# A change to a kernel

A Trainium2 kernel in raw Bass. Each change is traced through the code before it is run; then its result is given, and at the end why.

## The inputs

The reference program's inputs, by name, type and shape:

~~~text
L0_attn_x: float32 [2, 2048, 128]
L0_attn_wq: float32 [128, 128]
L0_attn_bq: float32 [128]
L0_attn_wk: float32 [128, 128]
L0_attn_bk: float32 [128]
L0_attn_wv: float32 [128, 128]
L0_attn_bv: float32 [128]
L0_ffn_router_w: float32 [128, 8]
L0_ffn_router_b: float32 [8]
L0_ffn_expert_w: float32 [8, 128, 128]
L0_ffn_expert_b: float32 [8, 128]
L1_attn_ln1_g: float32 [128]
L1_attn_ln1_b: float32 [128]
L1_attn_ln2_g: float32 [128]
L1_attn_ln2_b: float32 [128]
L1_attn_rms_in_w: float32 [128]
L1_attn_Wq: float32 [128, 128]
L1_attn_Wk: float32 [128, 128]
L1_attn_Wv: float32 [128, 256]
L1_attn_conv_q_w: float32 [128, 4]
L1_attn_conv_k_w: float32 [128, 4]
L1_attn_conv_v_w: float32 [256, 4]
L1_attn_Wa: float32 [128, 4]
L1_attn_dt_bias: float32 [4]
L1_attn_A_log: float32 [4]
L1_attn_Wb: float32 [128, 4]
L1_attn_Wg: float32 [128, 256]
L1_attn_o_norm_w: float32 [64]
L1_attn_Wo: float32 [256, 128]
L1_attn_W2: float32 [128, 128]
L1_attn_b2: float32 [128]
L1_ffn_gate_w: float32 [128, 8]
L1_ffn_gate_b: float32 [8]
L1_ffn_w1: float32 [8, 128, 512]
L1_ffn_b1: float32 [8, 512]
L1_ffn_w2: float32 [8, 512, 128]
L1_ffn_b2: float32 [8, 128]
~~~

## The kernel

This version passes the check below. Parts that the changes do not touch are left out, as marked.

~~~python
import concourse.bass as bass
from concourse import mybir
from contextlib import ExitStack
F32 = mybir.dt.float32
F32R = mybir.dt.float32r
ALU = mybir.AluOpType
ACT = mybir.ActivationFunctionType
AX = mybir.AxisListType
P = 128
B, S, D = 2, 2048, 128
TILES = B * S // P
GT = 4
# ... lines 13 to 18 left out
def wait_alone(eng, passed, sem, value):
    eng.wait_ge(sem, value)
    eng.sem_inc(passed, 1)
# ... lines 22 to 40 left out
class Chain:
    def __init__(self, eng, sem, passed=None):
        self.eng, self.sem, self.base, self.n, self.outer = eng, sem, 0, 0, []
        self.passed = passed
    def turn(self, i, per):
        self.outer.append((self.base, self.n, per))
        self.base, self.n = self.base + self.n + i * per, 0
# ... lines 48 to 62 left out
        ins = pe_nc.tensor.matmul(out, a, b, start=(start and n == 0), stop=(stop and n == 2),
                                  skip_group_check=skip)
# ... lines 65 to 68 left out
        self.nc, self.X, self.ident, self.psum, self.banks, self.passed = nc, X, ident, psum, banks, passed
# ... lines 70 to 98 left out
    def vector_normalize(self, dve, g, par, first=False):
# ... lines 100 to 120 left out
        self.nc, self.X, self.ident, self.psum, self.banks, self.passed = nc, X, ident, psum, banks, passed
# ... lines 122 to 150 left out
    def vector_normalize(self, dve, g, par, first=False):
# ... lines 152 to 169 left out
class Router(WholeFront):
    def __init__(self, ctx, sem, nc, name, X, ident, psum, W, router_w, router_b, biases=False):
# ... lines 172 to 190 left out
    def flat(self, t, g):
        return t[:, bass.ds(g, 1), :].rearrange("p o d -> p (o d)")
    def each(self, ap):
        return ap.unsqueeze(2).to_broadcast([P, TILES, E])
    def vector_front(self, dve, chain):
        nc = self.nc
        def low(g, par):
            dve.wait_ge(self.high_ready, g + 1)
            nc.vector.tensor_tensor(self.flat(self.xl, g), self.psum[:, self.banks[par], :],
                                    self.flat(self.xh, g).bitcast(F32), ALU.subtract).then_inc(self.low_ready, 1)
        def add_bias(g, par):
            dve.wait_ge(self.logits_ready, g + 1)
            nc.vector.tensor_tensor(
                self.lg[:, bass.ts(g, GT), :],
                self.psum[:, self.LOGITS[par], 0:GT * E].rearrange("p (t e) -> p t e", e=E),
                self.router_b.unsqueeze(1).to_broadcast([P, GT, E]), ALU.add).then_inc(self.logits_used, 1)
        self.vector_stats(dve, chain)
        self.vector_normalize(dve, 0, 0, first=True)
        self.vector_normalize(dve, 1, 1, first=True)
# ... lines 210 to 277 left out
    def scalar_exp(self, act):
        act.wait_ge(self.shifted_ready, 1)
        self.nc.scalar.activation(self.ex[:], self.ex[:], ACT.Exp).then_inc(self.exp_ready, 1)
# ... lines 281 to 286 left out
        def logits(g, par, first=False):
# ... lines 288 to 297 left out
        for par in range(2):
# ... lines 299 to 326 left out
def first_mixture(nc, name, X, ident, psum, W, A):
    with ExitStack() as ctx:
# ... lines 329 to 335 left out
        dve_chain = sem("dve_chain")
        staged, experts_ready, side_ready, pairs_ready, total_ready, x_ready, added = (
            sem("staged"), sem("experts_ready"), sem("side_ready"), sem("pairs_ready"), sem("total_ready"),
# ... lines 339 to 343 left out
        with nc.Block() as block:
            @block.vector
            def _(dve):
                chain = Chain(dve, dve_chain, W.passed)
                def combine(g, n):
                    last = {}
                    for e in range(E // 2):
                        for k in (n, n + 1):
                            if e == 0:
                                dve.wait_ge(experts_ready, g * GT + k + 1)
                            else:
                                dve.wait_ge(dve_chain, last[k])
# ... lines 356 to 408 left out
            def _(act):
                def stage(g, par):
                    nc.scalar.activation(sh[:, par, :], ro.flat(ro.xh, g), ACT.Copy)
                    nc.scalar.activation(sl[:, par, :], ro.flat(ro.xl, g), ACT.Copy).then_inc(staged, 1)
# ... lines 413 to 442 left out
            def _(pe):
# ... lines 444 to 454 left out
                pe.wait_ge(staged, 1)
# ... lines 456 to 461 left out
                pe.wait_ge(staged, 2)
                for k in range(GT):
                    experts(1, 1, k)
                with pe.Fori(1, GROUPS // 2) as j:
                    for par in range(2):
                        pe.wait_ge(staged, j * 2 + par + 1)
# ... lines 468 to 473 left out
def attention(nc, name, X, ident, neg_half, psum, W):
# ... lines 475 to 477 left out
    with ExitStack() as ctx:
# ... lines 479 to 491 left out
        dve_chain = sem("dve_chain")
# ... lines 493 to 496 left out
        staged, scores_ready, nbias_ready, exp_ready = (
            sem("staged"), sem("scores_ready"), sem("nbias_ready"), sem("exp_ready"))
        pt_ready, pT_even, pT_odd, out_ready, x_done = (
            sem("pt_ready"), sem("pT_even"), sem("pT_odd"), sem("out_ready"), sem("x_done"))
        with nc.Block() as block:
# ... lines 502 to 570 left out
            def _(pool):
                def stage(i, par):
                    cols = bass.ts(i, P)
                    nc.gpsimd.tensor_copy(qsh[:, par, :], qh[:, cols])
                    nc.gpsimd.tensor_copy(qsl[:, par, :], ql[:, cols]).then_inc(staged, 1)
# ... lines 576 to 586 left out
            def _(act):
                def parts(g, par):
                    act.wait_ge(fr.xt_ready, g + 1)
                    nc.scalar.activation(xT[:, par, :], psum[:, XB[par], :], ACT.Copy).then_inc(xT_ready, 1)
                    nc.scalar.activation(xh[:, par, :], psum[:, XB[par], :], ACT.Copy).then_inc(high_ready, 1)
# ... lines 592 to 605 left out
                def even(i, c):
                    act.wait_ge(pt_ready, i * NC + c + 1)
                    nc.scalar.activation(pT[:, c, :], psum[:, TB[c % 2], :], ACT.Copy).then_inc(pT_even, 1)
# ... lines 609 to 630 left out
            def _(pe):
# ... lines 632 to 645 left out
                def scores(i, par, b, c, first=False):
                    if c == 0:
                        pe.wait_ge(staged, i + 1)
# ... lines 649 to 653 left out
                def turn(i, c):
                    pe.wait_ge(exp_ready, i * NC + c + 1)
                    if c >= 2:
                        pe.wait_ge(pT_odd if c % 2 else pT_even, i * 2 + 1)
                    for k in range(4):
                        cols = slice((c * 4 + k) * P, (c * 4 + k + 1) * P)
                        ins = nc.tensor.transpose(psum[:, TB[c % 2], k * P:(k + 1) * P], prob[:, cols], ident[:])
                    ins.then_inc(pt_ready, 1)
# ... lines 662 to 705 left out
def second_mixture(nc, name, X, ident, psum, W, A):
    with ExitStack() as ctx:
# ... lines 708 to 711 left out
        flat = ro.flat
# ... lines 713 to 728 left out
        with nc.Block() as block:
            @block.vector
            def _(dve):
                dve_chain = sem("dve_chain")
# ... lines 733 to 737 left out
                def combine(e, g, par, half, q):
# ... lines 739 to 744 left out
                    nc.vector.tensor_tensor(flat(total, g), flat(total, g), weighted[:], ALU.add).then_inc(total_ready, 1)
# ... lines 746 to 804 left out
            def _(act):
                def high(e, par):
                    nc.scalar.activation(w1h[:, par, :], flat(w1, e), ACT.Copy).then_inc(w_high, 1)
                    nc.scalar.activation(w2h[:, par, :], flat(w2, e), ACT.Copy).then_inc(w_high, 1)
                def hidden(e, g, par):
# ... lines 810 to 814 left out
                    def part(c):
                        act.wait_ge(hf_ready, n * FC + c + 1)
                        nc.scalar.activation(hh[:, par, c, :], hf[:, c, :], ACT.Copy).then_inc(hh_ready, 1)
# ... lines 818 to 896 left out
H, KD, VD = 4, 32, 64
KEY, VAL = H * KD, H * VD
# ... lines 899 to 903 left out
        ins = nc.vector.bn_stats(stats[:, t, :], src[:, t, :])
    chain.link_alone(ins)
    for t in range(GT):
        ins = nc.vector.bn_aggr(mv[:, t, :], stats[:, t, :])
    return ins
def inverse_root(nc, pool, passed, sem, count, out, src, tmp, scale, eps, power):
    nc.gpsimd.tensor_scalar(tmp, src, scale, eps, ALU.mult, ALU.add).then_inc(sem, 1)
    wait_alone(pool, passed, sem, count + 1)
    nc.gpsimd.tensor_tensor(out, tmp, power, ALU.pow).then_inc(sem, 1)
def delta_inputs(nc, X, ident, neg_half, psum, W, M):
    with ExitStack() as ctx:
# ... lines 915 to 941 left out
        with nc.Block() as block:
            @block.vector
            def _(dve):
# ... lines 945 to 950 left out
                def convolve(g, par, pair):
                    last = {}
                    for i in range(1, CONV):
                        for c in pair:
                            if i == 1:
                                dve.wait_ge(acc0_ready, g * 4 + c + 1)
                            else:
                                dve.wait_ge(dve_chain, last[c])
# ... lines 959 to 1107 left out
            def _(act):
                a_ = nc.scalar
# ... lines 1110 to 1116 left out
                def turned(g):
                    act.wait_ge(ht_ready, g + 1)
                    a_.activation(hT[:], psum[:, TB, :], ACT.Copy, scale=M.rmsw[:]).then_inc(hT_ready, 1)
                def projected(g, par, c):
# ... lines 1121 to 1123 left out
                    a_.activation(cv[:, par, c, CONV - 1:], psum[:, PROJ[c % 2], :], ACT.Copy).then_inc(cv_ready, 1)
                def tanh(g, par, c, prev=True):
# ... lines 1126 to 1128 left out
                    a_.activation(th[:, c, :], acc[:, par, c, :], ACT.Tanh, scale=0.5).then_inc(th_ready, 1)
                def gate_tanh(g, prev=True):
                    for n in range(2):
# ... lines 1132 to 1134 left out
                        a_.activation(sg[:, 2 * n:2 * n + 2, :], psum[:, GATE[n], :].rearrange("p (t v) -> p t v", v=VAL),
                                      ACT.Tanh, scale=0.5).then_inc(sg_ready, 1)
                def squares(g, prev=True):
# ... lines 1138 to 1141 left out
                    a_.activation(sq2[:, 1, :], psum[:, NAT + 1, :], ACT.Square).then_inc(sq2_ready, 1)
# ... lines 1143 to 1199 left out
            def _(pe):
                def turn(g):
                    pe.wait_ge(h_ready, g + 1)
                    for t in range(GT):
                        ins = nc.tensor.transpose(psum[:, TB, t * P:(t + 1) * P], h[:, t, :], ident[:])
                    ins.then_inc(ht_ready, 1)
# ... lines 1206 to 1251 left out
def delta_decays(nc, psum, M):
    with ExitStack() as ctx:
        sb = lambda n, s, dt=F32: ctx.enter_context(nc.sbuf_tensor(f"dec_{n}", s, dt))
        sem = Semaphores(ctx, nc, "dec")
# ... lines 1256 to 1259 left out
        dve_chain, act_ready, na_ready, pe_ready, g_ready, tot_ready = (
            sem(n) for n in ("dve_chain", "act_ready", "na_ready", "pe_ready", "g_ready", "tot_ready"))
        flat = lambda t: t[:].rearrange("p t h -> p (t h)")
        def bc(ap):
            return ap.unsqueeze(1).to_broadcast([P, TILES, H])
        with nc.Block() as block:
            @block.vector
            def _(dve):
# ... lines 1268 to 1288 left out
                ch.link(v.tensor_tensor(tmp[:], tot[:], bc(M.hmask[:]), ALU.mult))
                ch.link(v.tensor_reduce(M.dec[:], tmp[:], AX.X, ALU.add))
            @block.scalar
            def _(act):
                act.wait_ge(na_ready, 1)
                nc.scalar.activation(u[:], na[:], ACT.Exp).then_inc(act_ready, 1)
                nc.scalar.activation(expA[:], M.alog[:], ACT.Exp).then_inc(act_ready, 1)
                nc.scalar.activation(tmp[:], M.ab[:, :, H:2 * H], ACT.Tanh, scale=0.5).then_inc(act_ready, 1)
                for n, dst in enumerate((M.gam, M.kap, tot)):
                    act.wait_ge(pe_ready, n + 1)
                    nc.scalar.activation(flat(dst), psum[:, n, 0:NQ], ACT.Exp).then_inc(tot_ready, 1)
            @block.tensor
            def _(pe):
                pe.wait_ge(g_ready, 1)
                for n, mask in enumerate((M.upto, M.after, M.ones)):
                    nc.tensor.matmul(psum[:, n, 0:NQ], mask[:], flat(M.g), start=True, stop=True)\
                        .then_inc(pe_ready, 1)
U = B * H
STEPS = TILES // B
LEVELS = 5
def delta_scan(nc, ident, psum, M):
    with ExitStack() as ctx:
        sb = lambda n, s, dt=F32: ctx.enter_context(nc.sbuf_tensor(f"sc_{n}", s, dt))
        sem = Semaphores(ctx, nc, "sc")
        ks, qs, kb, qg = (sb(n, [P, B, KEY]) for n in ("ks", "qs", "kb", "qg"))
        kt = sb("kt", [P, 2, B, KEY])
        R = sb("R", [P, B, H, VD + KD])
        gL = sb("gL", [P, B, H, P])
        km = sb("km", [P, B, H, P])
        T3 = sb("T3", [P, 2, B, 3, P])
        dec, caus = sb("decays", [P, B, H, P]), sb("causal", [P, B, H, P])
        Lt, At = sb("Lt", [P, B, H, P]), sb("At", [P, 2, B, H, P])
        T, TT, X = sb("T", [P, B, H, 32]), sb("TT", [P, B, H, 32]), sb("X", [P, B, H, 32])
        T64 = sb("T64", [64, B, H, 64])
        X2, X3 = sb("X2", [P, B, H, 32]), sb("X3", [P, B, H, 64])
        TTf = sb("TTf", [P, B, H, P])
# ... lines 1325 to 1335 stand in the diff
        BATCHES = range(B)
        def nth(i, bb):
            return i * B + bb + 1
        def tile(t, i, bb):
            return t[:, bass.ds(bb * STEPS + i, 1), :].rearrange("p o d -> p (o d)")
        def heads(ap, k):
            return ap.rearrange("p (h k) -> p h k", k=k)
        def each(t, i, bb, k):
            return tile(t, i, bb).unsqueeze(2).to_broadcast([P, H, k])
        def all_heads(ap):
            return ap.unsqueeze(1).to_broadcast([P, H, 32])
        def bank(bb, n, w, at=0):
# ... lines 1348 to 1350 left out
        def flat(ap):
            return ap.rearrange("p a b -> p (a b)")
        with nc.Block() as block:
            @block.gpsimd
            def _(pool):
                g_ = nc.gpsimd
                def prep(i, par, first=False):
                    for bb in BATCHES:
                        g_.tensor_tensor(gL[:, bb], M.upto[:].unsqueeze(1).to_broadcast([P, H, P]),
                                         each(M.g, i, bb, P), ALU.mult).then_inc(gl_ready, 1)
                        if not first:
                            wait_alone(pool, M.passed, scaled_r, nth(i, bb) - B)
                        g_.tensor_tensor(heads(kb[:, bb], KD), heads(tile(M.k, i, bb), KD), each(M.beta, i, bb, KD), ALU.mult)
                        g_.tensor_tensor(heads(qg[:, bb], KD), heads(tile(M.q, i, bb), KD), each(M.gam, i, bb, KD), ALU.mult)\
                            .then_inc(scaled, 1)
                    for bb in BATCHES:
                        if not first:
                            wait_alone(pool, M.passed, at_ready, nth(i, bb) - B)
                        wait_alone(pool, M.passed, dec_ready, nth(i, bb))
                        g_.affine_select(caus[:, bb], dec[:, bb], [[0, H], [1, P]], ALU.is_ge, 0.0,
                                         base=0, channel_multiplier=-1).then_inc(caus_ready, 1)
# ... lines 1372 to 1378 stand in the diff
                            .then_inc(scaled_r, 1)
                g_.memset(TTf[:], 0.0).then_inc(zeroed, 1)
                g_.memset(T64[:], 0.0).then_inc(zeroed, 1)
                g_.memset(Sd[:], 0.0).then_inc(zeroed, 1)
                pool.wait_ge(zeroed, 3)
                prep(0, 0, first=True)
                with pool.Fori(0, STEPS // 2 - 1) as j:
                    prep(j * 2 + 1, 1)
                    prep(j * 2 + 2, 0)
                prep(STEPS - 1, 1)
            @block.scalar
            def _(act):
                a_ = nc.scalar
                def stage(i):
# ... lines 1393 to 1406 stand in the diff
                        outputs(i - 1)
                    for bb in BATCHES:
                        act.wait_ge(T_ready, (i * LEVELS + LEVELS - 1) * B + bb + 1)
                        for n in range(4):
                            a_.activation(TTf[rows(n), bb, :, rows(n)], TT[rows(n), bb], ACT.Copy)
                        for n in range(2):
                            ins = a_.activation(T64[rows(n), bb, :, rows(n)], T[rows(n), bb], ACT.Copy)
                        ins.then_inc(diag_ready, 1)
                        act.wait_ge(x2_ready, nth(i, bb))
                        a_.activation(X2[96:128, bb], bank(bb, 0, 32)[96:128], ACT.Copy).then_inc(X2b_ready, 1)
                    for bb in BATCHES:
                        act.wait_ge(y2_ready, nth(i, bb))
                        a_.activation(T64[32:64, bb, :, 0:32], bank(bb, 1, 32)[32:64], ACT.Copy, scale=-1.0)\
                            .then_inc(T64_ready, 1)
# ... lines 1421 to 1426 stand in the diff
                    for bb in BATCHES:
                        act.wait_ge(uw_ready, nth(i, bb))
                        a_.activation(Wn[:, bb], bank(bb, 0, VD + KD)[:, :, VD:], ACT.Copy).then_inc(Wn_ready, 1)
                    for bb in BATCHES:
                        act.wait_ge(wt_ready, nth(i, bb))
                        a_.activation(WT[:, par, bb], psum[:, bb * 4 + 1, 0:P], ACT.Copy).then_inc(WT_ready, 1)
                def outputs(i):
                    for bb in BATCHES:
# ... lines 1435 to 1440 stand in the diff
                    prep(j * 2 + 2, 0, ahead=True, before=True)
                prep(STEPS - 1, 1, ahead=False, before=True)
                outputs(STEPS - 1)
            @block.vector
            def _(dve):
                v = nc.vector
                ch = Chain(dve, dve_chain, M.passed)
# ... lines 1448 to 1454 left out
                def delta(i, par):
                    for bb in BATCHES:
                        dve.wait_ge(ws_ready, nth(i, bb))
                        v.tensor_tensor(Dl[:, bb], flat(Us[:, par, bb]), psum[:, bb * 4 + 2, 0:VAL], ALU.subtract)\
                            .then_inc(delta_ready, 1)
                def state(i):
                    for bb in BATCHES:
                        dve.wait_ge(s_ready, nth(i, bb))
                        ins = v.tensor_tensor(St[:, bb], psum[:, bb * 4 + 2, VAL:2 * VAL], M.bmask[:], ALU.mult)
                        ch.mark(ins)
                    dve.wait_ge(ch.sem, ch.base + ch.n)
# ... lines 1466 to 1474 stand in the diff
                            src = psum[:, bb * 4 + half, :].rearrange("p (u k) -> p u k", u=2)
                            ins = v.tensor_tensor(Lt[:, bb, 2 * half:2 * half + 2, :], src[:, :, 0:P],
                                                  dec[:, bb, 2 * half:2 * half + 2, :], ALU.mult)
# ... lines 1478 to 1489 stand in the diff
                            ins = v.tensor_tensor(X[rows(n), bb], Lt[rows(n), bb, :, rows(n)],
                                                  M.pairs[rows(n)].unsqueeze(1).to_broadcast([32, H, 32]), ALU.mult)
                        ch.mark(ins)
                    dve.wait_ge(ch.sem, ch.base + ch.n)
                    for bb in BATCHES:
# ... lines 1495 to 1497 left out
                    for bb in BATCHES:
                        v.transpose(T[:, bb], TT[:, bb]).then_inc(T_ready, 1)
                    for l in range(1, LEVELS):
                        for bb in BATCHES:
                            inverse(i, l, bb)
                        for bb in BATCHES:
                            update(i, l, bb)
                        if l == 1 and not first:
                            state(i - 1)
                    for bb in BATCHES:
                        dve.wait_ge(x2_ready, nth(i, bb))
                        v.tensor_copy(X2[32:64, bb], bank(bb, 0, 32)[32:64]).then_inc(X2_ready, 1)
                    for bb in BATCHES:
                        dve.wait_ge(y2_ready, nth(i, bb))
                        v.tensor_scalar(TTf[0:32, bb, :, 32:64], bank(bb, 1, 32, 256)[0:32], -1.0, None, ALU.mult)\
                            .then_inc(TTd_ready, 1)
# ... lines 1514 to 1519 stand in the diff
                    dve.wait_ge(Us_ready, nth(i, B - 1))
                PER = 2 * B + (LEVELS - 1) * B
# ... lines 1522 to 1534 stand in the diff
            def _(pe):
                mm = nc.tensor.matmul
                alone = lambda s, n: wait_alone(pe, M.passed, s, n)
                def blocks(bb, out_bank, left, right):
                    for u in range(H):
                        for n in range(4):
                            ins = mm(bank(bb, out_bank, 32)[rows(n), u, :], left(u, rows(n)), right(u, rows(n)),
                                     start=True, stop=True)
                    return ins
                def recur_a(i, par):
                    for bb in BATCHES:
                        pe.wait_ge(WT_ready, nth(i, bb))
                        pe.wait_ge(S_ready, nth(i, bb))
                        mm(psum[:, bb * 4 + 2, 0:VAL], WT[:, par, bb, :], Sd[:, bb, :], start=True, stop=True)\
                            .then_inc(ws_ready, 1)
                        pe.wait_ge(o_used, nth(i, bb))
                        mm(psum[:, bb * 4 + 3, 0:VAL], T3[:, par, bb, 2, :], Sd[:, bb, :], start=True, stop=False,
                           skip_group_check=True)
                def recur_b(i, par):
                    for bb in BATCHES:
                        pe.wait_ge(delta_ready, nth(i, bb))
                        mm(psum[:, bb * 4 + 2, VAL:2 * VAL], kt[:, par, bb, :], Dl[:, bb, :], start=True, stop=True)\
                            .then_inc(s_ready, 1)
                        for h in range(H):
# ... lines 1559 to 1586 stand in the diff
                            if l == 1:
                                alone(at_ready, nth(i, bb))
                            alone(T_ready, (i * LEVELS + l - 1) * B + bb + 1)
                            blocks(bb, 0, lambda u, r: Lt[r, bb, u, r], lambda u, r: T[r, bb, u, :]).then_inc(x_ready, 1)
                        for bb in BATCHES:
                            alone(X_ready, (i * (LEVELS - 1) + l - 1) * B + bb + 1)
                            blocks(bb, 1, lambda u, r: TT[r, bb, u, :], lambda u, r: X[r, bb, u, :]).then_inc(y_ready, 1)
                    for bb in BATCHES:
                        alone(T_ready, (i * LEVELS + LEVELS - 1) * B + bb + 1)
                        for u in range(H):
                            for n in (0, 2):
                                ins = mm(bank(bb, 0, 32)[rows(n + 1), u, :], Lt[rows(n), bb, u, rows(n + 1)], T[rows(n), bb, u, :],
                                         start=True, stop=True)
                        ins.then_inc(x2_ready, 1)
                    for bb in BATCHES:
                        alone(X2_ready, nth(i, bb))
                        alone(X2b_ready, nth(i, bb))
                        for u in range(H):
                            mm(bank(bb, 1, 32)[32:64, u, :], TT[32:64, bb, u, :], X2[32:64, bb, u, :], start=True, stop=True)
                        for u in range(H):
                            for n in (0, 2):
                                ins = mm(bank(bb, 1, 32, 256)[rows(n), u, :], X2[rows(n + 1), bb, u, :],
                                         TT[rows(n + 1), bb, u, :], start=True, stop=True)
                        ins.then_inc(y2_ready, 1)
                    for bb in BATCHES:
                        for s in (T64_ready, diag_ready, TTa_ready, TTd_ready):
                            alone(s, nth(i, bb))
                        for u in range(H):
# ... lines 1615 to 1620 stand in the diff
                            ins = mm(bank(bb, 1, 64)[0:64, u, :], X3[64:128, bb, u, :], TTf[64:128, bb, u, 64:128],
                                     start=True, stop=True)
                        ins.then_inc(y3_ready, 1)
                    for bb in BATCHES:
                        pe.wait_ge(TTf_ready, nth(i, bb))
                        pe.wait_ge(scaled_r, nth(i, bb))
                        for u in range(H):
                            ins = mm(bank(bb, 0, VD + KD)[:, u, :], TTf[:, bb, u, :], R[:, bb, u, :], start=True, stop=True)
                        ins.then_inc(uw_ready, 1)
                    for bb in BATCHES:
# ... lines 1631 to 1641 stand in the diff
    with ExitStack() as ctx:
        sb = lambda n, s, dt=F32: ctx.enter_context(nc.sbuf_tensor(f"out_{n}", s, dt))
        sem = Semaphores(ctx, nc, "out")
# ... lines 1645 to 1651 left out
        dve_chain, consts = sem("dve_chain"), sem("consts")
# ... lines 1653 to 1657 left out
        def tiles4(ap):
            return ap.unsqueeze(1).to_broadcast([P, GT, D])
# ... lines 1660 to 1663 left out
        with nc.Block() as block:
            @block.vector
            def _(dve):
                v = nc.vector
                ch = Chain(dve, dve_chain, W.passed)
# ... lines 1669 to 1671 left out
                def weigh(g, par, first=False):
# ... lines 1673 to 1675 left out
                    ch.link(v.tensor_tensor(by_head(o1[:]), by_head(M.v[:, bass.ts(g, GT), :]),
                                            r[:, par, :].unsqueeze(2).to_broadcast([P, GT * H, VD]), ALU.mult))
# ... lines 1678 to 1777 left out
            def _(act):
# ... lines 1779 to 1782 left out
                def turned(g):
                    act.wait_ge(ot_ready, g + 1)
                    nc.scalar.activation(oT[:], psum[:, OT[0]:OT[1] + 1, :], ACT.Copy).then_inc(oT_ready, 1)
                def step(g, ahead=2):
# ... lines 1787 to 1791 left out
                    nc.scalar.activation(hT[:], psum[:, HT, :], ACT.Copy).then_inc(hT_ready, 1)
# ... lines 1793 to 1802 left out
            def _(pe):
                def turn(g):
                    pe.wait_ge(o1_ready, g + 1)
                    for n in range(2):
                        for t in range(GT):
                            ins = nc.tensor.transpose(psum[:, OT[n], t * P:(t + 1) * P], o1[:, t, n * P:(n + 1) * P], ident[:])
                    ins.then_inc(ot_ready, 1)
# ... lines 1810 to 1846 left out
        M = Holder()
        M.passed = W.passed
        M.mv, M.rstd = sb("mean_var", [P, TILES, 2]), sb("rstd", [P, TILES])
        M.q, M.k = sb("q", [P, TILES, KEY]), sb("k", [P, TILES, KEY])
        M.v, M.gate = sb("v", [P, TILES, VAL]), sb("gate", [P, TILES, VAL])
        M.ab = sb("ab", [P, TILES, 2 * H])
        M.g, M.beta, M.gam, M.kap = (sb(n, [P, TILES, H]) for n in ("g", "beta", "gam", "kap"))
        M.dec = sb("dec", [P, TILES])
        M.wq, M.wk, M.wv, M.wg = sb("wq", [P, KEY]), sb("wk", [P, KEY]), sb("wv", [P, VAL]), sb("wg", [P, VAL])
        M.wab, M.wo, M.w2 = sb("wab", [P, 2 * H]), sb("wo", [P, 2, D]), sb("w2", [P, D])
        M.ln1g, M.ln1b, M.ln2g, M.ln2b, M.b2 = (sb(n, [P, D]) for n in ("ln1g", "ln1b", "ln2g", "ln2b", "b2"))
        M.rmsw, M.convw, M.onw = sb("rmsw", [P, 1]), sb("convw", [P, 4, CONV]), sb("onw", [P, VD])
        M.dtb, M.alog = sb("dtb", [P, H]), sb("alog", [P, H])
        consts = sb("masks", [P, MASK_COLS])
        M.upto, M.after, M.ones = (consts[:, n * P:(n + 1) * P] for n in range(3))
        M.bmask, M.hmask = consts[:, 384:640], consts[:, 640:644]
        M.eye32, M.level = consts[:, 644:676], consts[:, 676:836].rearrange("p (l k) -> p l k", k=32)
        M.pairs = consts[:, 836:868]
        a = lambda n: A[f"L1_attn_{n}"]
        row = lambda n: a(n).partition_broadcast(P)
        M.loads = [
            (M.wq[:], a("Wq")), (M.wk[:], a("Wk")), (M.wv[:], a("Wv")), (M.wg[:], a("Wg")),
            (M.wab[:, 0:H], a("Wa")), (M.wab[:, H:], a("Wb")), (M.wo[:], a("Wo").rearrange("(n p) d -> p n d", p=P)),
            (M.w2[:], a("W2")), (M.ln1g[:], row("ln1_g")), (M.ln1b[:], row("ln1_b")), (M.ln2g[:], row("ln2_g")),
            (M.ln2b[:], row("ln2_b")), (M.b2[:], row("b2")), (M.rmsw[:], a("rms_in_w").unsqueeze(1)),
            (M.convw[:, 0, :], a("conv_q_w")), (M.convw[:, 1, :], a("conv_k_w")),
# ... lines 1873 to 1875 left out
        M.n_loads = len(M.loads)
# ... lines 1877 to 1881 left out
def masks():
    import numpy as np
    r, c = np.arange(P)[:, None], np.arange(P)[None, :]
    upto, after, ones = r <= c, r > c, np.ones((P, P))
    bmask = (r // KD) == (np.arange(VAL)[None, :] // VD)
    hmask = (r // KD) == np.arange(H)[None, :]
# ... lines 1888 to 1892 left out
def build(nc, A, out, phases=(0,1,2,3,4,5)):
    ctx = ExitStack()
    with ctx:
# ... lines 1896 to 1898 left out
        ident = sb("ident", [P, P])
        neg_half = sb("neg_half", [P, GT])
        psum = ctx.enter_context(nc.psum_tensor("psum", [P, 8, 512], F32))
        W = Holder()
        W.passed = sem("passed")
# ... lines 1904 to 1920 left out
        with (nc.sbuf_tensor("ew", [P, E * D], F32) as ew, nc.sbuf_tensor("wraw", [P, 3, D], F32) as wraw,
              nc.sbuf_tensor("b1raw", [E * FC, P], F32) as b1raw, nc.sbuf_tensor("b2raw", [E, D], F32) as b2raw, nc.Block() as block):
            @block.sync
            def _(sp):
# ... lines 1925 to 1930 left out
                sp.dma_start(W.bq[:], A["L0_attn_bq"].unsqueeze(1)).then_inc(w_loaded, 16)
                sp.dma_start(W.bk[:], A["L0_attn_bk"].unsqueeze(1)).then_inc(w_loaded, 16)
# ... lines 1933 to 1949 left out
            def _(act):
                act.wait_ge(w_loaded, 208)
                nc.scalar.activation(W.ewh[:], ew[:], ACT.Copy).then_inc(w_high, 1)
# ... lines 1953 to 1956 left out
                for n, h in enumerate((W.wqh, W.wkh, W.wv)):
                    nc.scalar.activation(h[:], psum[:, 0, n * D:(n + 1) * D], ACT.Copy).then_inc(w_high, 1)
# ... lines 1959 to 2017 left out
~~~

## The check

Each version is built for the chip and then run in the instruction-level simulator with its race detector on. The run must end, and the outputs must be finite and agree with the reference within bounds. A version can fail by a data race, a semaphore race, a deadlock, NaN or inf, wrong values, a read of memory that it has not written, or a refusal by the build. The simulator fills memory that was never written with NaN and refuses most reads of bytes that still belong to an earlier tile.

## Change 1, to the kernel above

~~~diff
--- before.py
+++ after.py
@@ -1325,11 +1325,11 @@
         Us, Wn, WT = sb("Us", [P, 2, B, H, VD]), sb("Wn", [P, B, H, KD]), sb("WT", [P, 2, B, P])
         Dl = sb("delta", [P, B, VAL])
         Sd, St = sb("state", [P, B, VAL]), sb("state_new", [P, B, VAL])
-        (dve_chain, staged, scaled, scaled_r, gl_ready, t4_ready, T4_ready, seg_ready, dec_ready, caus_ready, kk_ready,
+        (dve_chain, staged, scaled, scaled_r, gl_ready, t4_ready, km_ready, T3_ready, seg_ready, dec_ready, caus_ready, kk_ready,
          lt_ready, at_ready, x_ready, X_ready, y_ready, T_ready, x2_ready, X2_ready, X2b_ready, y2_ready, diag_ready,
          T64_ready, TTa_ready, TTd_ready, x3_ready, X3_ready, y3_ready, TTf_ready, uw_ready, Us_ready, Wn_ready,
          wt_ready, WT_ready, ws_ready, delta_ready, o_ready, o_used, s_ready, S_ready, zeroed) = (sem(n) for n in (
-            "dve_chain staged scaled scaled_r gl_ready t4_ready T4_ready seg_ready dec_ready caus_ready kk_ready "
+            "dve_chain staged scaled scaled_r gl_ready t4_ready km_ready T3_ready seg_ready dec_ready caus_ready kk_ready "
             "lt_ready at_ready x_ready X_ready y_ready T_ready x2_ready X2_ready X2b_ready y2_ready diag_ready "
             "T64_ready TTa_ready TTd_ready x3_ready X3_ready y3_ready TTf_ready uw_ready Us_ready Wn_ready "
             "wt_ready WT_ready ws_ready delta_ready o_ready o_used s_ready S_ready zeroed").split())
@@ -1372,7 +1372,7 @@
                     for bb in BATCHES:
                         if not first:
                             wait_alone(pool, M.passed, uw_ready, nth(i, bb) - B)
-                            wait_alone(pool, M.passed, o_used, nth(i, bb) - 1)
+                            wait_alone(pool, M.passed, o_used, nth(i, bb) - 2)
                         g_.tensor_tensor(heads(kt[:, par, bb], KD), heads(tile(M.k, i, bb), KD), each(M.kap, i, bb, KD), ALU.mult)
                         g_.tensor_tensor(R[:, bb, :, 0:VD], heads(tile(M.v, i, bb), VD), each(M.beta, i, bb, VD), ALU.mult)
                         g_.tensor_tensor(R[:, bb, :, VD:], heads(kb[:, bb], KD), each(M.gam, i, bb, KD), ALU.mult)\
@@ -1393,14 +1393,12 @@
                     for bb in BATCHES:
                         a_.activation(ks[:, bb], tile(M.k, i, bb), ACT.Copy)
                         a_.activation(qs[:, bb], tile(M.q, i, bb), ACT.Copy).then_inc(staged, 1)
+                def decays(i, par, bb):
+                    act.wait_ge(seg_ready, nth(i, bb))
+                    a_.activation(flat(dec[:, bb]), psum[:, bb * 4 + 3, :], ACT.Exp).then_inc(dec_ready, 1)
+                    act.wait_ge(km_ready, nth(i, bb))
+                    a_.activation(flat(T3[:, par, bb]), psum[:, bb * 4 + 2, P:], ACT.Copy).then_inc(T3_ready, 1)
                 def prep(i, par, ahead, before):
-                    for bb in BATCHES:
-                        act.wait_ge(t4_ready, nth(i, bb))
-                        for h in range(H):
-                            a_.activation(km[:, bb, h], psum[:, bb * 4, 0:P], ACT.Copy, scale=M.hmask[:, h:h + 1])
-                        a_.activation(flat(T3[:, par, bb]), psum[:, bb * 4, P:], ACT.Copy).then_inc(T4_ready, 1)
-                        act.wait_ge(seg_ready, nth(i, bb))
-                        a_.activation(flat(dec[:, bb]), psum[:, bb * 4 + 1, :], ACT.Exp).then_inc(dec_ready, 1)
                     if ahead:
                         stage(i + 1)
                     if before:
@@ -1421,6 +1419,8 @@
                         a_.activation(TTf[64:96, bb, :, 96:128], bank(bb, 1, 32, 256)[64:96], ACT.Copy, scale=-1.0)\
                             .then_inc(TTa_ready, 1)
                     for bb in BATCHES:
+                        if ahead:
+                            decays(i + 1, 1 - par, bb)
                         act.wait_ge(y3_ready, nth(i, bb))
                         a_.activation(TTf[0:64, bb, :, 64:128], bank(bb, 1, 64)[0:64], ACT.Copy, scale=-1.0)\
                             .then_inc(TTf_ready, 1)
@@ -1435,6 +1435,8 @@
                         act.wait_ge(o_ready, nth(i, bb))
                         a_.activation(tile(M.v, i, bb), psum[:, bb * 4 + 3, 0:VAL], ACT.Copy).then_inc(o_used, 1)
                 stage(0)
+                for bb in BATCHES:
+                    decays(0, 0, bb)
                 prep(0, 0, ahead=True, before=False)
                 with act.Fori(0, STEPS // 2 - 1) as j:
                     prep(j * 2 + 1, 1, ahead=True, before=True)
@@ -1466,9 +1468,12 @@
                     for bb in BATCHES:
                         v.scalar_tensor_tensor(Sd[:, bb], Sd[:, bb], M.dec[:, bass.ds(bb * STEPS + i, 1)], St[:, bb],
                                                ALU.mult, ALU.add).then_inc(S_ready, 1)
-                def prep(i, par, first=False):
-                    if not first:
-                        delta(i - 1, 1 - par)
+                def mask_keys(i):
+                    for bb in BATCHES:
+                        dve.wait_ge(t4_ready, nth(i, bb))
+                        v.tensor_tensor(km[:, bb], psum[:, bb * 4 + 2, 0:P].unsqueeze(1).to_broadcast([P, H, P]),
+                                        M.hmask[:].unsqueeze(2).to_broadcast([P, H, P]), ALU.mult).then_inc(km_ready, 1)
+                def prep(i, par, first=False, ahead=True):
                     for bb in BATCHES:
                         dve.wait_ge(kk_ready, nth(i, bb))
                         for half in range(2):
@@ -1478,12 +1483,14 @@
                         ins.then_inc(lt_ready, 1)
                         dve.wait_ge(caus_ready, nth(i, bb))
                         if not first:
-                            dve.wait_ge(o_used, nth(i, bb) - 1)
+                            dve.wait_ge(o_used, nth(i, bb) - 2)
                         for half in range(2):
                             src = psum[:, bb * 4 + half, :].rearrange("p (u k) -> p u k", u=2)
                             ins = v.tensor_tensor(At[:, par, bb, 2 * half:2 * half + 2, :], src[:, :, P:2 * P],
                                                   caus[:, bb, 2 * half:2 * half + 2, :], ALU.mult)
                         ins.then_inc(at_ready, 1)
+                    if not first:
+                        delta(i - 1, 1 - par)
                     dve.wait_ge(lt_ready, nth(i, B - 1))
                     for bb in BATCHES:
                         for n in range(4):
@@ -1514,6 +1521,8 @@
                     for bb in BATCHES:
                         dve.wait_ge(x3_ready, nth(i, bb))
                         v.tensor_copy(X3[64:128, bb], bank(bb, 0, 64)[64:128]).then_inc(X3_ready, 1)
+                    if ahead:
+                        mask_keys(i + 1)
                     for bb in BATCHES:
                         dve.wait_ge(Wn_ready, nth(i, bb))
                         v.tensor_copy(Us[:, par, bb], bank(bb, 0, VD + KD)[:, :, 0:VD]).then_inc(Us_ready, 1)
@@ -1522,13 +1531,14 @@
                 dve.wait_ge(zeroed, 3)
                 dve.sem_inc(S_ready, B)
                 dve.sem_inc(o_used, B)
+                mask_keys(0)
                 prep(0, 0, first=True)
                 with dve.Fori(0, STEPS // 2 - 1) as j:
                     ch.turn(j, 2 * (PER + B))
                     prep(j * 2 + 1, 1)
                     prep(j * 2 + 2, 0)
                 ch.leave(STEPS // 2 - 1)
-                prep(STEPS - 1, 1)
+                prep(STEPS - 1, 1, ahead=False)
                 delta(STEPS - 1, 1)
                 state(STEPS - 1)
             @block.tensor
@@ -1559,28 +1569,31 @@
                             ins = mm(psum[:, bb * 4 + 3, h * VD:(h + 1) * VD], At[:, par, bb, h, :],
                                      Dl[:, bb, h * VD:(h + 1) * VD], start=False, stop=True, skip_group_check=True)
                         ins.then_inc(o_ready, 1)
-                def prep(i, par, first=False):
+                def turn(i, first=False):
                     for bb in BATCHES:
                         pe.wait_ge(staged, nth(i, bb))
                         pe.wait_ge(scaled, nth(i, bb))
                         if not first:
+                            pe.wait_ge(S_ready, nth(i, bb) - B)
+                            pe.wait_ge(o_used, nth(i, bb) - B)
+                        for n, t in enumerate((ks, kb, qs, qg)):
+                            ins = nc.tensor.transpose(psum[:, bb * 4 + 2, n * P:(n + 1) * P], t[:, bb, :], ident[:])
+                        ins.then_inc(t4_ready, 1)
+                        pe.wait_ge(gl_ready, nth(i, bb))
+                        mm(psum[:, bb * 4 + 3, :], M.after[:], flat(gL[:, bb]), start=True, stop=True).then_inc(seg_ready, 1)
+                def prep(i, par, first=False, ahead=True):
+                    for bb in BATCHES:
+                        if not first:
                             pe.wait_ge(Us_ready, nth(i, bb) - B)
                             pe.wait_ge(WT_ready, nth(i, bb) - B)
-                        for n, t in enumerate((ks, kb, qs, qg)):
-                            ins = nc.tensor.transpose(psum[:, bb * 4, n * P:(n + 1) * P], t[:, bb, :], ident[:])
-                        ins.then_inc(t4_ready, 1)
-                        pe.wait_ge(gl_ready, nth(i, bb))
-                        mm(psum[:, bb * 4 + 1, :], M.after[:], flat(gL[:, bb]), start=True, stop=True).then_inc(seg_ready, 1)
-                    if not first:
-                        recur_a(i - 1, 1 - par)
-                    for bb in BATCHES:
-                        pe.wait_ge(T4_ready, nth(i, bb))
+                        pe.wait_ge(T3_ready, nth(i, bb))
                         pe.wait_ge(dec_ready, nth(i, bb))
                         for h in range(H):
                             ins = mm(psum[:, bb * 4 + h // 2, (h % 2) * 256:(h % 2 + 1) * 256], km[:, bb, h, :],
                                      flat(T3[:, par, bb, 0:2, :]), start=True, stop=True)
                         ins.then_inc(kk_ready, 1)
                     if not first:
+                        recur_a(i - 1, 1 - par)
                         recur_b(i - 1, 1 - par)
                     for l in range(1, LEVELS):
                         for bb in BATCHES:
@@ -1615,6 +1628,8 @@
                             ins = mm(bank(bb, 0, 64)[64:128, u, :], Lt[0:64, bb, u, 64:128], T64[0:64, bb, u, :],
                                      start=True, stop=True)
                         ins.then_inc(x3_ready, 1)
+                    if ahead:
+                        turn(i + 1)
                     for bb in BATCHES:
                         alone(X3_ready, nth(i, bb))
                         for u in range(H):
@@ -1631,11 +1646,12 @@
                         pe.wait_ge(Wn_ready, nth(i, bb))
                         nc.tensor.transpose(psum[:, bb * 4 + 1, 0:P], flat(Wn[:, bb]), ident[:]).then_inc(wt_ready, 1)
                 pe.wait_ge(zeroed, 3)
+                turn(0, first=True)
                 prep(0, 0, first=True)
                 with pe.Fori(0, STEPS // 2 - 1) as j:
                     prep(j * 2 + 1, 1)
                     prep(j * 2 + 2, 0)
-                prep(STEPS - 1, 1)
+                prep(STEPS - 1, 1, ahead=False)
                 recur_a(STEPS - 1, 1)
                 recur_b(STEPS - 1, 1)
 def delta_outputs(nc, X, ident, neg_half, psum, W, M):
~~~

### Trace

1. The diff, hunk by hunk.
 - Semaphores: `T4_ready` goes; `km_ready` and `T3_ready` come.
 - Pool: `o_used` threshold goes from `nth(i, bb) - 1` to `- 2` before `kt`, `R`.
 - ACT: the leading t4/seg block becomes `decays(i, par, bb)`, which reads bank bb*4+3 into `dec`, then bank bb*4+2 into `T3`. It runs one step ahead, before the `y3_ready` wait.
 - ACT prologue: `decays(0, 0, bb)` is called for both batches.
 - DVE: new `mask_keys` writes `km` from bank bb*4+2. `delta(i-1)` moves behind the `At` writes, and the `o_used` threshold of `At` becomes `- 2`.
 - DVE: `mask_keys(i + 1)` sits after the X3 copies, and `mask_keys(0)` in the prologue.
 - PE: `turn(i)` holds the transposes and the seg matmul, now in banks +2 and +3. `turn(i+1)` follows x3, and `recur_a` follows kk.
 - Last trips: `ahead=False` on DVE and PE.

2. The thresholds on `o_used`. DVE starts it at B = 2 with `dve.sem_inc(o_used, B)`, and each output adds 1, so output (i, bb) brings it to nth(i,bb)+2. `kt[:, par, bb]` at step i was last read by `recur_b(i-2)`, whose `o_ready` leads to value nth(i-2,bb)+2 = nth(i,bb)-2. The new wait asks for exactly that. At i=1 it asks for 1 and 2, met by the initial 2. At i=2 it asks for 3 and 4, which are outputs (0,0) and (0,1). At i=15 it asks for 29 and 30, outputs of step 13. `At[:, par, bb]` has the same readers and count. The old extra request, output (i-1,0) at bb=1, protected neither buffer. `R` is single, but `uw_ready` for i-1 stays.

3. Can the initial increment of `o_used` race with ACT's increments? ACT's first needs `o_ready`, which needs `recur_a(0)` past `pe.wait_ge(o_used, 1)`, which needs DVE's increment. The order is fixed. The later increments come from ACT alone.

4. Banks +2 and +3 are now shared by turn and recurrence. `turn(i+1)` waits `S_ready >= nth(i+1,bb)-2` = nth(i,bb). Starting from 2, state(i-1,bb) brings it there. That state follows DVE's reads of `psum[:, bb*4+2, VAL:]`, and delta(i-1) is earlier on DVE. Bank +3: `o_used >= nth(i,bb)` means output (i-1,bb) is copied out. In trip 0, turn(1) asks for 1 and 2, already present; its previous bank contents came from turn(0), whose readers gave `T3_ready` and `dec_ready`, waited for in prep(0). Before turn(15), step 14's waits ask for state(13) and outputs(13). Closed.

5. The reverse: may `recur_a(i-1)` overwrite turn(i)'s banks too early? It comes after the kk loop over both batches, which waits `T3_ready` and `dec_ready` for (i, bb). ACT copies T3 only after `act.wait_ge(km_ready, ...)`, so DVE's read is covered as well. The wait also keeps ACT and DVE from reading bank +2 together; the Trainium skill's PSUM page says even two reads of one bank and quadrant collide. ACT's Exp reads bank +3 while DVE reads +2, different banks.

6. Accumulation in bank +3: `recur_a` opens with `start=True, stop=False` on 0:256, then `recur_b` adds with `start=False`. Nothing between them now writes bank +3. The `start=True` for `VAL:2*VAL` in bank +2 clears only bits, and the 0:VAL data there is finished and already consumed through `delta_ready`.

7. Banks +0 and +1: kk(i) writes them after `Us_ready` and `WT_ready` of i-1. Bank 0's readers are Wn and Us, and Us waits for Wn; bank 1's last reader is WT. Both waits moved along with the kk block. The x and y matmuls still follow `at_ready`.

8. Is `dec`, a single buffer, overwritten while in use? ACT writes dec(i+1) after `seg_ready(i+1)`. PE issues that matmul after `alone(at_ready, nth(i, bb))` at l == 1. `at_ready` follows Lt's read on DVE and `caus_ready`, which ends Pool's read. Both readers are done.

9. `km`, also single: DVE writes km(i+1) after `t4_ready(i+1)`. It had already waited `kk_ready(i,bb)`, the end of PE's reads. PE reads km(i+1) after `T3_ready(i+1)`, itself behind `km_ready`. `T3[:, 1-par]` for i+1 replaces step i-1, whose slot 2 was read by `recur_a(i-1)`; ACT waited `o_ready(i-1)` in outputs, and that matmul is earlier on PE. The TensorE page states that matmuls complete in program order.

10. The removed ACT block carried the `t4_ready` wait that protected `ks` and `qs` before `stage(i + 1)`. Now decays(i) of both batches precedes it and waits `seg_ready(i,bb)`, a matmul after the transposes. In the prologue, `decays(0, 0, bb)` does the same before stage(1). Closed.

11. Pool inputs: gL(i+1) and kb/qg(i+1) are written after Pool's own `dec_ready(i)` waits, hence after turn(i) read them. kb's use in R is covered by `scaled_r`.

12. Moved delta: `Dl(i-1)` replaces `Dl(i-2)`, last read by recur_b(i-2). `ws_ready(i-1)` comes from a later PE matmul, and DVE also waited output (i-2,bb). It reads `Us[:, 1-par]`, while prep(i) writes `Us[:, par]` at its end.

13. Deadlock, middle trip i=2. PE kk(2) needs T3(2) and dec(2), made in ACT prep(1). DVE At(2) needs kk(2), caus(2) and outputs(0), all earlier. PE recur_a(1) needs state(0), run at l=1 in DVE prep(1). Then delta(1), recur_b(1), outputs(1), and state(1) after l=1. turn(3) needs staged(3), issued at the head of ACT prep(2), and scaled(3), for which Pool needs only uw(1) and outputs(0) to leave prep(2). DVE mask_keys(3) needs both turns, which precede PE's X3 waits, and X3 was issued before mask_keys. ACT decays(3,0) needs no y3. No cycle.

14. Last trip and counts: turn, mask_keys and decays each cover 0 and then 1 to 15; `ahead=False` suppresses 16 on all three engines. `PER` is unaffected because `mask_keys` makes no chain mark.

15. Legality: `mask_keys` has one PSUM input and one SBUF input on VectorE, with broadcast shapes [P, H, P] matching `km[:, bb]`; `M.hmask` is a loaded constant. Every name used is created in the list, which grows by one semaphore.

16. Weighing: no fault was found on any schedule. The riskiest new access is turn(i+1) overwriting banks +2 and +3 inside step i; the `S_ready` and `o_used` waits, with the +2 offset, close it exactly. `bank` lies partly unseen but is unchanged. The forecast is a pass.

Verdict before the run: it passes the check (chance of passing: 90 in 100).

### Result

The version passed the check.

## Why change 1 passed

A near version deadlocked:

~~~text
DeadlockException: Deadlock detected!
simulate(): machine quiescent with 22 timeline(s) still parked — deadlock:
  core 0 I-10406: parked on SemWait { wait: SyncWait { sync_type: semaphore, id: 165, ant_name: Some("sc_T_ready"), wait_mode: sem_ge_reg, wait_value: None, wait_reg: Some("PE_tmp_10403") }, receive_overhead_ns: 12 }
  core 0 I-11894: parked on SemWait { wait: SyncWait { sync_type: semaphore, id: 97, ant_name: Some("barrier_Pool_Activation_PE_DVE_SP_release"), wait_mode: sem_ge_imm, wait_value: Some(1), wait_reg: None }, receive_overhead_ns: 0 }
[cut]
~~~

From that version to this one (the hunks that bear on the fault; 11 others are left out):

~~~diff
--- before.py
+++ after.py
@@ -1394,14 +1394,14 @@
                         a_.activation(ks[:, bb], tile(M.k, i, bb), ACT.Copy)
                         a_.activation(qs[:, bb], tile(M.q, i, bb), ACT.Copy).then_inc(staged, 1)
+                def decays(i, par, bb):
+                    act.wait_ge(seg_ready, nth(i, bb))
+                    a_.activation(flat(dec[:, bb]), psum[:, bb * 4 + 3, :], ACT.Exp).then_inc(dec_ready, 1)
+                    act.wait_ge(km_ready, nth(i, bb))
+                    a_.activation(flat(T3[:, par, bb]), psum[:, bb * 4 + 2, P:], ACT.Copy).then_inc(T3_ready, 1)
                 def prep(i, par, ahead, before):
-                    for bb in BATCHES:
-                        act.wait_ge(t4_ready, nth(i, bb))
-                        for h in range(H):
-                            a_.activation(km[:, bb, h], psum[:, bb * 4, 0:P], ACT.Copy, scale=M.hmask[:, h:h + 1])
-                        a_.activation(flat(T3[:, par, bb]), psum[:, bb * 4, P:], ACT.Copy).then_inc(T4_ready, 1)
-                        act.wait_ge(seg_ready, nth(i, bb))
-                        a_.activation(flat(dec[:, bb]), psum[:, bb * 4 + 1, :], ACT.Exp).then_inc(dec_ready, 1)
                     if ahead:
                         stage(i + 1)
+                    if before:
+                        outputs(i - 1)
                     for bb in BATCHES:
                         act.wait_ge(T_ready, (i * LEVELS + LEVELS - 1) * B + bb + 1)
@@ -1413,6 +1413,4 @@
                         act.wait_ge(x2_ready, nth(i, bb))
                         a_.activation(X2[96:128, bb], bank(bb, 0, 32)[96:128], ACT.Copy).then_inc(X2b_ready, 1)
-                    if before:
-                        outputs(i - 1)
                     for bb in BATCHES:
                         act.wait_ge(y2_ready, nth(i, bb))
@@ -1467,7 +1469,10 @@
                         v.scalar_tensor_tensor(Sd[:, bb], Sd[:, bb], M.dec[:, bass.ds(bb * STEPS + i, 1)], St[:, bb],
                                                ALU.mult, ALU.add).then_inc(S_ready, 1)
-                def prep(i, par, first=False):
-                    if not first:
-                        delta(i - 1, 1 - par)
+                def mask_keys(i):
+                    for bb in BATCHES:
+                        dve.wait_ge(t4_ready, nth(i, bb))
+                        v.tensor_tensor(km[:, bb], psum[:, bb * 4 + 2, 0:P].unsqueeze(1).to_broadcast([P, H, P]),
+                                        M.hmask[:].unsqueeze(2).to_broadcast([P, H, P]), ALU.mult).then_inc(km_ready, 1)
+                def prep(i, par, first=False, ahead=True):
                     for bb in BATCHES:
                         dve.wait_ge(kk_ready, nth(i, bb))
@@ -1479,5 +1484,5 @@
                         dve.wait_ge(caus_ready, nth(i, bb))
                         if not first:
-                            dve.wait_ge(o_used, nth(i, bb) - 1)
+                            dve.wait_ge(o_used, nth(i, bb) - 2)
                         for half in range(2):
                             src = psum[:, bb * 4 + half, :].rearrange("p (u k) -> p u k", u=2)
@@ -1485,4 +1490,6 @@
                                                   caus[:, bb, 2 * half:2 * half + 2, :], ALU.mult)
                         ins.then_inc(at_ready, 1)
+                    if not first:
+                        delta(i - 1, 1 - par)
                     dve.wait_ge(lt_ready, nth(i, B - 1))
                     for bb in BATCHES:
@@ -1581,4 +1593,7 @@
                                      flat(T3[:, par, bb, 0:2, :]), start=True, stop=True)
                         ins.then_inc(kk_ready, 1)
+                    if not first:
+                        recur_a(i - 1, 1 - par)
+                        recur_b(i - 1, 1 - par)
                     for l in range(1, LEVELS):
                         for bb in BATCHES:
@@ -1597,6 +1612,4 @@
                                          start=True, stop=True)
                         ins.then_inc(x2_ready, 1)
-                    if not first:
-                        recur_b(i - 1, 1 - par)
                     for bb in BATCHES:
                         alone(X2_ready, nth(i, bb))
~~~

The place most exposed to a deadlock is the `At` wait on `o_used`. DVE starts `o_used` at 2, and output (k, bb) raises it to nth(k,bb)+2. The new `dve.wait_ge(o_used, nth(i, bb) - 2)` asks at i=1 for 1 and 2, already present; later it asks only for output (i-2, bb). That matters because `delta(i - 1, 1 - par)` now follows `At`, and `recur_b(i-1)` waits for `delta_ready`.

The near version asked `nth(i, bb) - 1`. At i=1, bb=1 that is 3, output (0,0). It needs `recur_b(0)`, which stood after x2 on PE, behind the inverse levels. PE at l=1 waits `T_ready` >= 11 for batch 0. DVE makes that only after both `At` writes, so the cycle closes. ACT's `outputs(i - 1)` also stood behind the last `T_ready` wait.

The message parks a wait on `sc_T_ready` through `PE_tmp_10403`; the trip is likely i=1, as the value sits in a register. The rule comes from the code: a wait may not need work queued behind it, here through another engine.

The kernel before the change kept `- 1` safely: `delta` came first, and `recur_b` and `outputs` came before the levels. The new order with `- 1` would also cycle (not run).

The trace in hindsight. The forecast was right. Steps 2 and 13 decided it: the recount puts the request at 1 and 2 for i=1 and 3 and 4 for i=2, and step 13 places delta, `recur_b` and outputs without a cycle. Step 13 is false where it says Pool "needs only uw(1) and outputs(0) to leave prep(2)"; Pool also waits for `at_ready` of step 1 and `dec_ready` of step 2. Both are produced without `turn(3)`, so the conclusion stands. Step 16 names the bank +2 and +3 reuse as riskiest, but the near run broke on the `o_used` threshold and the placing of `recur_b` and `outputs`. The pass settles the simulator's view of ordering and values, nothing about the chip.

To carry over. When recurrence work moves across a buffer wait in a software-pipelined loop with a preset semaphore, compute which step's output each threshold demands, for each batch, and check that its producer chain stands before any wait fed by work that the blocked engine has queued behind that buffer wait.
